# A change to a kernel

A Trainium2 kernel in Tile for eight cores. Each change is traced through the code before it is run; then its result is given, and at the end why.

## The inputs

From the reference program:

~~~python
kernel_name = 'mk_hybrid_d1_jaxref_r8_4175bf'
~~~

The reference program's inputs, by name, type and shape, before any split over the cores:

~~~text
L0_attn_a_x: bfloat16 [16, 256, 128]
L0_attn_a_w_in: bfloat16 [384, 128]
L0_attn_a_b_in: bfloat16 [384]
L0_attn_a_w_out: bfloat16 [128, 128]
L0_attn_a_b_out: bfloat16 [128]
L0_attn_b_W_x: bfloat16 [128, 96]
L0_attn_b_W_dt: bfloat16 [64, 128]
L0_attn_b_b_dt: bfloat16 [128]
L0_attn_b_A_log: bfloat16 [128, 16]
L0_attn_b_D: bfloat16 [128]
L0_attn_b_W_out: bfloat16 [128, 128]
L0_attn_b_b_out: bfloat16 [128]
L0_ffn_gate_w: bfloat16 [128, 8]
L0_ffn_w1: bfloat16 [8, 128, 512]
L0_ffn_w2: bfloat16 [8, 512, 128]
~~~

## The kernel

This version passes the check below.

~~~python
import concourse.bass as bass
from concourse import mybir
BF = mybir.dt.bfloat16
F32 = mybir.dt.float32
F32R = mybir.dt.float32r
ALU = mybir.AluOpType
ACT = mybir.ActivationFunctionType
NB = 2
L = 256
D = 128
NE = 8
NS = 16
EPS_LN = 1e-5
EPS_SCAN = 1e-12
def input_shard_spec():
    return {"L0_attn_a_x": (("core_a", "core_b", "hbm"), None, None)}
def kernel(tc, ins, outs):
    nc = tc.nc
    out = outs[0]
    ts_ = nc.vector.tensor_scalar
    with tc.sbuf_pool(name="const", bufs=1) as cp, tc.sbuf_pool(name="work", bufs=2) as wp, \
            tc.psum_pool(name="psum", bufs=1) as pp:
        def ps(tag, shape, dt, bufs):
            return pp.tile(shape, dt, name=tag, tag=tag, bufs=bufs)
        def ps_f(shape, dt=F32):
            return ps("fm", shape, dt, 1)
        def ps_s(shape, dt=F32):
            return ps("sm", shape, dt, 1)
        nc.scalar.preload_act_table_set("natural_log_exp_and_others")
        dma = nc.sync.dma_start
        x_sb = cp.tile([128, NB, 2, D], BF, name="x_sb")
        dma(out=x_sb[:].rearrange("p b i d -> p b (i d)"),
            in_=ins["L0_attn_a_x"][:, :, :].rearrange("b (p i) d -> p b (i d)", i=2))
        wo = cp.tile([128, D], BF, name="wo")
        dma(out=wo[:], in_=ins["L0_attn_a_w_out"][:, :])
        wv = cp.tile([128, D], BF, name="wv")
        dma(out=wv[:], in_=ins["L0_attn_a_w_in"][:, :].rearrange("(h c) d -> h c d", c=24)[:, 16:24, :])
        bv = cp.tile([128, 1], BF, name="bv")
        dma(out=bv[:], in_=ins["L0_attn_a_b_in"][:].rearrange("(h c one) -> h c one", c=24, one=1)[:, 16:24, :])
        bo = cp.tile([1, D], BF, name="bo")
        dma(out=bo[:], in_=ins["L0_attn_a_b_out"][:].rearrange("(o d) -> o d", o=1))
        gw_bf = cp.tile([128, NE], BF, name="gw_bf")
        dma(out=gw_bf[:], in_=ins["L0_ffn_gate_w"][:, :])
        w1 = cp.tile([128, NE, 512], BF, name="w1")
        w2 = cp.tile([128, NE, 4, D], BF, name="w2")
        w1v = ins["L0_ffn_w1"][:, :, :].rearrange("e d f -> d e f")
        w2v = ins["L0_ffn_w2"][:, :, :].rearrange("e (p k) d -> p e k d", k=4)
        for q in range(2):
            dma(out=w1[:, 4 * q:4 * q + 4], in_=w1v[:, 4 * q:4 * q + 4])
            dma(out=w2[:, 4 * q:4 * q + 4], in_=w2v[:, 4 * q:4 * q + 4])
        alog = cp.tile([128, NS], BF, name="alog")
        dma(out=alog[:], in_=ins["L0_attn_b_A_log"][:, :])
        wx = cp.tile([128, 96], BF, name="wx")
        dma(out=wx[:], in_=ins["L0_attn_b_W_x"][:, :])
        wdt = cp.tile([64, D], BF, name="wdt")
        dma(out=wdt[:], in_=ins["L0_attn_b_W_dt"][:, :])
        bdt = cp.tile([128, 1], BF, name="bdt")
        dma(out=bdt[:], in_=ins["L0_attn_b_b_dt"][:].rearrange("(d o) -> d o", o=1))
        dsk = cp.tile([128, 1], BF, name="dsk")
        dma(out=dsk[:], in_=ins["L0_attn_b_D"][:].rearrange("(d o) -> d o", o=1))
        wout = cp.tile([128, D], BF, name="wout")
        dma(out=wout[:], in_=ins["L0_attn_b_W_out"][:, :])
        bout = cp.tile([1, D], BF, name="bout")
        dma(out=bout[:], in_=ins["L0_attn_b_b_out"][:].rearrange("(o d) -> o d", o=1))
        ones = cp.tile([128, D], BF, name="ones")
        nc.vector.memset(ones[:], 1.0)
        onesf = cp.tile([128, L], F32, name="onesf")
        nc.vector.memset(onesf[:], 1.0)
        ident = cp.tile([128, 128], BF, name="ident")
        nc.gpsimd.affine_select(out=ident[:], in_=ones[:], pattern=[[-1, 128]], compare_op=ALU.is_equal,
                                fill=0.0, base=0, channel_multiplier=1)
        identf = cp.tile([128, 128], F32, name="identf")
        nc.vector.tensor_copy(identf[:], ident[:])
        tri = cp.tile([128, 128], BF, name="tri")
        nc.gpsimd.affine_select(out=tri[:], in_=ones[:], pattern=[[1, 128]], compare_op=ALU.is_ge,
                                fill=0.0, base=0, channel_multiplier=-1)
        eps_ln = cp.tile([128, 1], F32, name="eps_ln")
        nc.vector.memset(eps_ln[:], EPS_LN)
        eps_sc = cp.tile([128, 1], F32, name="eps_sc")
        nc.vector.memset(eps_sc[:], EPS_SCAN)
        one_c = cp.tile([128, 1], F32, name="one_c")
        nc.vector.memset(one_c[:], 1.0)
        gw = cp.tile([128, NE], F32, name="gw")
        nc.vector.tensor_copy(gw[:], gw_bf[:])
        p = ps_s([128, 128], BF)
        nc.tensor.transpose(p[:], wo[:], ident[:])
        woT = cp.tile([128, D], BF, name="woT")
        nc.vector.tensor_copy(woT[:], p[:])
        p = ps_s([128, 128])
        nc.tensor.matmul(p[:], wv[:], woT[:], start=True, stop=True)
        wc = cp.tile([128, D], BF, name="wc")
        nc.vector.tensor_copy(wc[:], p[:])
        p = ps_s([1, D])
        nc.tensor.matmul(p[:], bv[:], woT[:], start=True, stop=True)
        bc = cp.tile([1, D], BF, name="bc")
        nc.vector.tensor_add(bc[:], p[:], bo[:])
        def norm_coefs(src, nm):
            st = wp.tile([128, 2, 6], F32, name=f"st_{nm}", bufs=1)
            mv = wp.tile([128, 2, 2], F32, name=f"mv_{nm}", bufs=1)
            for i in range(2):
                nc.vector.bn_stats(st[:, i], src[:, i])
                nc.vector.bn_aggr(mv[:, i], st[:, i])
            rs = wp.tile([128, 2], F32, name=f"rs_{nm}", bufs=1)
            nc.scalar.activation(rs[:], mv[:, :, 1], ACT.Ln, bias=eps_ln[:])
            nc.scalar.activation(rs[:], rs[:], ACT.Exp, scale=-0.5)
            return mv, rs
        def layernorm(src, nm, dt):
            mv, rs = norm_coefs(src, nm)
            xn = wp.tile([128, 2, D], dt, name=f"xn_{nm}", bufs=1)
            for i in range(2):
                ts_(xn[:, i], src[:, i], mv[:, i, 0:1], rs[:, i:i + 1], op0=ALU.subtract, op1=ALU.mult)
            return xn
        def to_feature_major(xn, nm, dt, pool):
            p = pool([128, 2, 128], dt)
            for i in range(2):
                nc.tensor.transpose(p[:, i], xn[:, i], (ident if dt == BF else identf)[:])
            xt = wp.tile([128, L], dt, name=f"xt_{nm}", bufs=1)
            nc.vector.tensor_copy(xt[:].rearrange("d (p i) -> d i p", i=2), p[:])
            return xt
        def tok(xt, i):
            return xt.rearrange("d (p i) -> d p i", i=2)[:, :, i]
        def stage_attn(b):
            x = x_sb[:, b]
            xn = layernorm(x, f"a{b}", BF)
            xt = to_feature_major(xn, f"a{b}", BF, ps_s)
            p = ps_s([128, 2, D])
            for i in range(2):
                nc.tensor.matmul(p[:, i], tok(xt[:], i), wc[:], start=True, stop=False)
                nc.tensor.matmul(p[:, i], ones[0:1, :], bc[:], start=False, stop=True)
            x1 = wp.tile([128, 2, D], F32, name=f"x1_{b}", bufs=1)
            nc.vector.tensor_add(x1[:], x, p[:])
            return x1
        def stage_ffn(src, nm, pat, dst):
            xn = layernorm(src, nm, F32)
            xt = to_feature_major(xn, nm, F32, ps_f)
            lg = ps_f([128, 2, NE])
            for i in range(2):
                nc.tensor.matmul(lg[:, i], tok(xt[:], i), gw[:], start=True, stop=True)
            top = wp.tile([128, 2, 8], F32, name="top")
            for i in range(2):
                nc.vector.max(top[:, i], lg[:, i])
            el = wp.tile([128, 2, NE], F32, name="el")
            nc.vector.tensor_tensor(el[:], lg[:], top[:, :, 0:1].to_broadcast([128, 2, NE]), op=ALU.subtract)
            msk = wp.tile([128, 2, NE], F32, name="msk")
            nc.vector.tensor_tensor(msk[:], lg[:], top[:, :, 1:2].to_broadcast([128, 2, NE]), op=ALU.is_ge)
            nc.scalar.activation(el[:], el[:], ACT.Exp)
            nc.vector.tensor_mul(el[:], el[:], msk[:])
            den = wp.tile([128, 2], F32, name="den")
            nc.vector.reduce_sum(den[:], el[:], axis=mybir.AxisListType.X)
            nc.vector.reciprocal(den[:], den[:])
            cw = wp.tile([128, 2, NE], BF, name="cw")
            nc.vector.tensor_mul(cw[:], el[:], den[:][:, :, None].to_broadcast([128, 2, NE]))
            yield
            xs = wp.tile([128, NE, L], BF, name="xs")
            h = wp.tile([128, NE, 4, L], BF, name="h")
            acc = ps("acc", [128, 2, D], F32, 1)
            k = 0
            for e2 in range(NE // 2):
                cb = ps_f([128, 2, L])
                for j in range(2):
                    for i in range(2):
                        e = 2 * e2 + j
                        nc.tensor.matmul(tok(cb[:, j], i), cw[:, i, e:e + 1].to_broadcast([128, 128]), ident[:],
                                         start=True, stop=True)
                nc.vector.tensor_tensor(xs[:, 2 * e2:2 * e2 + 2], cb[:], xt[:][:, None, :].to_broadcast([128, 2, L]),
                                        op=ALU.mult)
                for j in range(2):
                    e = 2 * e2 + j
                    w1e = w1[:, e].rearrange("d (p k) -> d p k", k=4)
                    for k2 in range(2):
                        hp = ps("h", [128, 2, L], F32, 3)
                        for kk in range(2):
                            nc.tensor.matmul(hp[:, kk], w1e[:, :, 2 * k2 + kk], xs[:, e], start=True, stop=True)
                        dsth = h[:, e, 2 * k2:2 * k2 + 2]
                        if pat[k % len(pat)] == "A":
                            nc.scalar.activation(dsth, hp[:], ACT.Relu)
                        else:
                            nc.vector.tensor_scalar_max(dsth, hp[:], 0.0)
                        k += 1
                    for kk in range(4):
                        for i in range(2):
                            nc.tensor.matmul(acc[:, i], tok(h[:, e, kk], i), w2[:, e, kk],
                                             start=(e == 0 and kk == 0 and i == 0),
                                             stop=(e == NE - 1 and kk == 3), skip_group_check=True)
                    yield
            nc.vector.tensor_add(dst[:], src[:], acc[:])
        diag_a = cp.tile([128, NS, 128], F32R, name="diag_a")
        def prep_scan():
            ea = cp.tile([128, NS], F32, name="ea")
            nc.scalar.activation(ea[:], alog[:], ACT.Exp)
            for n in range(NS):
                nc.gpsimd.tensor_scalar(diag_a[:, n], identf[:], ea[:, n:n + 1], -1.0, op0=ALU.mult, op1=ALU.mult)
            p = ps_s([64, 128], BF)
            nc.tensor.transpose(p[:], wx[:, 0:64], ident[:])
            wxt = cp.tile([64, 128], BF, name="wxt")
            nc.vector.tensor_copy(wxt[:], p[:])
            p = ps_s([128, 128])
            nc.tensor.matmul(p[:], wxt[:], wdt[:], start=True, stop=True)
            wxd = cp.tile([128, 128], BF, name="wxd")
            nc.vector.tensor_copy(wxd[:], p[:])
            bdtf = cp.tile([128, 1], F32, name="bdtf")
            nc.vector.tensor_copy(bdtf[:], bdt[:])
            dskf = cp.tile([128, 1], F32, name="dskf")
            nc.vector.tensor_copy(dskf[:], dsk[:])
            return wxd, bdtf, dskf
        def stage_scan(b, src, x3, wxd, bdtf, dskf):
            u = layernorm(src, f"s{b}", BF)
            ut = to_feature_major(u, f"s{b}", BF, ps_s)
            dp = ps_s([128, L])
            nc.tensor.matmul(dp[:], wxd[:], ut[:], start=True, stop=True)
            bcp = ps_s([128, 2, 32])
            for k in range(2):
                nc.tensor.matmul(bcp[:, k], ut[:, k * 128:(k + 1) * 128], wx[:, 64:96], start=True, stop=True)
            ab = wp.tile([128, L], F32, name="ab")
            nc.scalar.activation(ab[:], dp[:], ACT.Abs, bias=bdtf[:])
            re = wp.tile([128, L], F32, name="re")
            ts_(re[:], dp[:], bdtf[:], 0.0, op0=ALU.add, op1=ALU.max)
            nc.scalar.activation(ab[:], ab[:], ACT.Exp, scale=-1.0)
            nc.scalar.activation(ab[:], ab[:], ACT.Ln, bias=one_c[:])
            dl = wp.tile([128, L], F32, name="dl")
            nc.vector.tensor_add(dl[:], ab[:], re[:])
            bcs = wp.tile([128, 2, 32], F32, name="bcs")
            nc.vector.tensor_copy(bcs[:], bcp[:])
            yield
            sc = wp.tile([128, L + 1], F32, name="sc")
            nc.vector.memset(sc[:, L:L + 1], 0.0)
            nc.vector.tensor_tensor_scan(sc[:, 0:L][:, ::-1], onesf[:], dl[:][:, ::-1], 0.0, op0=ALU.mult, op1=ALU.add)
            sr = wp.tile([128, L], F32R, name="sr")
            nc.vector.tensor_copy(sr[:], sc[:, 1:L + 1])
            dut = wp.tile([128, L], BF, name="dut")
            nc.vector.tensor_mul(dut[:], dl[:], ut[:])
            dup = ps_s([128, 2, 128], BF)
            for k in range(2):
                nc.tensor.transpose(dup[:, k], dut[:, k * 128:(k + 1) * 128], ident[:])
            du = wp.tile([128, 2, 128], BF, name="du")
            nc.vector.tensor_copy(du[:], dup[:])
            W = wp.tile([128, 2, NS, 128], BF, name="W")
            for k in range(2):
                for g in range(2):
                    s = slice(8 * g, 8 * g + 8)
                    nc.gpsimd.tensor_tensor(
                        W[:, k, s], du[:, k][:, None, :].to_broadcast([128, 8, 128]),
                        bcs[:, k, s][:, :, None].to_broadcast([128, 8, 128]), op=ALU.mult)
            yield
            P = wp.tile([128, 2, NS, 128], BF, name="P")
            PW = wp.tile([128, 2, NS, 128], BF, name="PW")
            X = wp.tile([128, 2, NS, 128], BF, name="X")
            yf = wp.tile([128, L], BF, name="yf")
            uD = wp.tile([128, L], F32, name="uD")
            ts_(uD[:], ut[:], dskf[:], None, op0=ALU.mult)
            for k in range(2):
                for g in range(4):
                    zp = ps("sc", [128, 4, 128], F32, 2)
                    nc.tensor.matmul(zp[:], sr[:, k * 128:(k + 1) * 128], diag_a[:, 4 * g:4 * g + 4],
                                     start=True, stop=True)
                    nc.scalar.activation(P[:, k, 4 * g:4 * g + 4], zp[:], ACT.Exp)
                    if g == 1:
                        yield
                yield
                R = wp.tile([128, NS, 128], BF, name="R")
                for g in range(2):
                    s = slice(8 * g, 8 * g + 8)
                    lp = wp.tile([128, 8, 128], F32, name="lp")
                    nc.scalar.activation(lp[:], P[:, k, s], ACT.Ln, bias=eps_sc[:])
                    nc.scalar.activation(R[:, s], lp[:], ACT.Exp, scale=-1.0)
                    nc.vector.tensor_mul(PW[:, k, s], P[:, k, s], W[:, k, s])
                    yield
                dc = wp.tile([128, NS, 128], BF, name="dc")
                for n in range(NS):
                    nc.gpsimd.tensor_scalar(dc[:, n], ident[:], bcs[:, k, 16 + n:17 + n], 1.0, op0=ALU.mult,
                                            op1=ALU.mult)
                for g in range(4):
                    s = slice(4 * g, 4 * g + 4)
                    np_ = ps("sc", [128, 4, 128], F32, 2)
                    if k == 1:
                        nc.tensor.matmul(np_[:], ones[:], PW[:, 0, s], start=True, stop=False)
                    nc.tensor.matmul(np_[:], tri[:], PW[:, k, s], start=(k == 0), stop=True)
                    nc.vector.tensor_mul(X[:, k, s], np_[:], R[:, s])
                    if g % 2:
                        yield
                yp = ps_s([128, 128])
                for n in range(NS):
                    nc.tensor.matmul(yp[:], X[:, k, n], dc[:, n], start=(n == 0), stop=(n == NS - 1))
                nc.vector.tensor_add(yf[:, k * 128:(k + 1) * 128], yp[:], uD[:, k * 128:(k + 1) * 128])
            op_ = ps_s([128, 2, D])
            for i in range(2):
                nc.tensor.matmul(op_[:, i], tok(yf[:], i), wout[:], start=True, stop=False)
                nc.tensor.matmul(op_[:, i], ones[0:1, :], bout[:], start=False, stop=True)
            nc.vector.tensor_add(x3[:], src[:], op_[:])
        def stage_out(b, mine):
            every = wp.tile([128, 8, 2 * D], BF, name=f"every{b}", bufs=1)
            with tc.collective(replica_groups=[list(range(8))], shared_outs=[every[:]], sems=1) as cc:
                (recv,) = cc.sems
                cc.remote_dma_broadcast_einops(every[:], mine[:].rearrange("p i d -> p (i d)"), remote_sem=recv,
                                               repeat="R p f -> S p R f")
                cc.wait_inc(recv, 16, acquire=[every[:]])
            ov = out[:, :, :].rearrange("(r two) (p i) d -> two p r (i d)", two=2, i=2)
            nc.sync.dma_start(out=ov[b], in_=every[:])
        def new_x2(b):
            return wp.tile([128, 2, D], F32, name=f"x2_{b}", bufs=1)
        def new_o(b):
            return wp.tile([128, 2, D], BF, name=f"o_{b}", bufs=1)
        def new_x3(b):
            return wp.tile([128, 2, D], F32, name=f"x3_{b}", bufs=1)
        def run(*gens):
            gens = list(gens)
            while gens:
                for g in list(gens):
                    if next(g, gens) is gens:
                        gens.remove(g)
        x2 = [new_x2(b) for b in range(NB)]
        x3 = [new_x3(b) for b in range(NB)]
        o = [new_o(b) for b in range(NB)]
        x1 = [stage_attn(0)]
        run(stage_ffn(x1[0], "f0", "AAD", x2[0]))
        x1.append(stage_attn(1))
        sp = prep_scan()
        run(stage_scan(0, x2[0], x3[0], *sp), stage_ffn(x1[1], "f1", "AAAAAAAD", x2[1]))
        run(stage_scan(1, x2[1], x3[1], *sp), stage_ffn(x3[0], "g0", "AAAAAAAD", o[0]))
        stage_out(0, o[0])
        run(stage_ffn(x3[1], "g1", "AAD", o[1]))
        stage_out(1, o[1])
~~~

## The check

Each version is built for the chip and then run in the instruction-level simulator with its race detector on. The run must end, and the outputs must be finite and agree with the reference within bounds. A version can fail by a data race, a semaphore race, a deadlock, NaN or inf, wrong values, a read of memory that it has not written, or a refusal by the build. The simulator fills memory that was never written with NaN and refuses most reads of bytes that still belong to an earlier tile. Tile gives a tile its slot at its first write; tiles of one tag take their slots in the order in which the code first writes them, while other ready work may be reordered; a deadlock over slots is found when the kernel is built. The race detector takes semaphore waits and drains, with what follows from them, as order. Queue order serves between TensorE's matmuls and transposes, except in the row-tile case below; on another engine it does not order a compute instruction's write after an earlier compute instruction's read, whatever the distance. It also counts as data races, when nothing orders them, two engines on one PSUM bank and 32-partition quadrant, reads included; two matmuls from different row tiles of one tiling mode into one bank and quadrant; and two Pool instructions in which different Q7 cores both read or both write the same 16 partitions, the cores being counted from each operand's start partition. A wait on an engine's compute instruction covers its earlier compute instructions. Most reads of SBUF or PSUM bytes last written under another tensor's name are refused, padding included.

## Change 1, to the kernel above

~~~diff
--- before.py
+++ after.py
@@ -19,7 +19,8 @@
     out = outs[0]
     ts_ = nc.vector.tensor_scalar
     with tc.sbuf_pool(name="const", bufs=1) as cp, tc.sbuf_pool(name="work", bufs=2) as wp, \
-            tc.psum_pool(name="psum", bufs=1) as pp:
+            tc.psum_pool(name="psum", bufs=1) as pp, \
+            tc.manual_schedule(engines={mybir.EngineType.Pool}):
         def ps(tag, shape, dt, bufs):
             return pp.tile(shape, dt, name=tag, tag=tag, bufs=bufs)
         def ps_f(shape, dt=F32):
@@ -41,6 +42,12 @@
         dma(out=bo[:], in_=ins["L0_attn_a_b_out"][:].rearrange("(o d) -> o d", o=1))
         gw_bf = cp.tile([128, NE], BF, name="gw_bf")
         dma(out=gw_bf[:], in_=ins["L0_ffn_gate_w"][:, :])
+        alog = cp.tile([128, NS], BF, name="alog")
+        dma(out=alog[:], in_=ins["L0_attn_b_A_log"][:, :])
+        wx = cp.tile([128, 96], BF, name="wx")
+        dma(out=wx[:], in_=ins["L0_attn_b_W_x"][:, :])
+        wdt = cp.tile([64, D], BF, name="wdt")
+        dma(out=wdt[:], in_=ins["L0_attn_b_W_dt"][:, :])
         w1 = cp.tile([128, NE, 512], BF, name="w1")
         w2 = cp.tile([128, NE, 4, D], BF, name="w2")
         w1v = ins["L0_ffn_w1"][:, :, :].rearrange("e d f -> d e f")
@@ -48,12 +55,6 @@
         for q in range(2):
             dma(out=w1[:, 4 * q:4 * q + 4], in_=w1v[:, 4 * q:4 * q + 4])
             dma(out=w2[:, 4 * q:4 * q + 4], in_=w2v[:, 4 * q:4 * q + 4])
-        alog = cp.tile([128, NS], BF, name="alog")
-        dma(out=alog[:], in_=ins["L0_attn_b_A_log"][:, :])
-        wx = cp.tile([128, 96], BF, name="wx")
-        dma(out=wx[:], in_=ins["L0_attn_b_W_x"][:, :])
-        wdt = cp.tile([64, D], BF, name="wdt")
-        dma(out=wdt[:], in_=ins["L0_attn_b_W_dt"][:, :])
         bdt = cp.tile([128, 1], BF, name="bdt")
         dma(out=bdt[:], in_=ins["L0_attn_b_b_dt"][:].rearrange("(d o) -> d o", o=1))
         dsk = cp.tile([128, 1], BF, name="dsk")
@@ -64,6 +65,8 @@
         dma(out=bout[:], in_=ins["L0_attn_b_b_out"][:].rearrange("(o d) -> o d", o=1))
         ones = cp.tile([128, D], BF, name="ones")
         nc.vector.memset(ones[:], 1.0)
+        wsrc = cp.tile([128, 512], BF, name="wsrc")
+        nc.vector.memset(wsrc[:], 1.0)
         onesf = cp.tile([128, L], F32, name="onesf")
         nc.vector.memset(onesf[:], 1.0)
         ident = cp.tile([128, 128], BF, name="ident")
@@ -144,12 +147,11 @@
             msk = wp.tile([128, 2, NE], F32, name="msk")
             nc.vector.tensor_tensor(msk[:], lg[:], top[:, :, 1:2].to_broadcast([128, 2, NE]), op=ALU.is_ge)
             nc.scalar.activation(el[:], el[:], ACT.Exp)
-            nc.vector.tensor_mul(el[:], el[:], msk[:])
+            cw = wp.tile([128, 2, NE], BF, name="cw")
+            nc.vector.tensor_mul(cw[:], el[:], msk[:])
             den = wp.tile([128, 2], F32, name="den")
-            nc.vector.reduce_sum(den[:], el[:], axis=mybir.AxisListType.X)
+            nc.vector.reduce_sum(den[:], cw[:], axis=mybir.AxisListType.X)
             nc.vector.reciprocal(den[:], den[:])
-            cw = wp.tile([128, 2, NE], BF, name="cw")
-            nc.vector.tensor_mul(cw[:], el[:], den[:][:, :, None].to_broadcast([128, 2, NE]))
             yield
             xs = wp.tile([128, NE, L], BF, name="xs")
             h = wp.tile([128, NE, 4, L], BF, name="h")
@@ -183,7 +185,9 @@
                                              start=(e == 0 and kk == 0 and i == 0),
                                              stop=(e == NE - 1 and kk == 3), skip_group_check=True)
                     yield
-            nc.vector.tensor_add(dst[:], src[:], acc[:])
+            for i in range(2):
+                nc.vector.scalar_tensor_tensor(dst[:, i], acc[:, i], den[:, i:i + 1], src[:, i], op0=ALU.mult,
+                                               op1=ALU.add)
         diag_a = cp.tile([128, NS, 128], F32R, name="diag_a")
         def prep_scan():
             ea = cp.tile([128, NS], F32, name="ea")
@@ -235,12 +239,16 @@
             du = wp.tile([128, 2, 128], BF, name="du")
             nc.vector.tensor_copy(du[:], dup[:])
             W = wp.tile([128, 2, NS, 128], BF, name="W")
+            dc = wp.tile([128, 2, NS, 128], BF, name="dc")
             for k in range(2):
                 for g in range(2):
                     s = slice(8 * g, 8 * g + 8)
                     nc.gpsimd.tensor_tensor(
                         W[:, k, s], du[:, k][:, None, :].to_broadcast([128, 8, 128]),
                         bcs[:, k, s][:, :, None].to_broadcast([128, 8, 128]), op=ALU.mult)
+                for n in range(NS):
+                    nc.gpsimd.tensor_scalar(dc[:, k, n], ident[:], bcs[:, k, 16 + n:17 + n], 1.0, op0=ALU.mult,
+                                            op1=ALU.mult)
             yield
             P = wp.tile([128, 2, NS, 128], BF, name="P")
             PW = wp.tile([128, 2, NS, 128], BF, name="PW")
@@ -265,10 +273,6 @@
                     nc.scalar.activation(R[:, s], lp[:], ACT.Exp, scale=-1.0)
                     nc.vector.tensor_mul(PW[:, k, s], P[:, k, s], W[:, k, s])
                     yield
-                dc = wp.tile([128, NS, 128], BF, name="dc")
-                for n in range(NS):
-                    nc.gpsimd.tensor_scalar(dc[:, n], ident[:], bcs[:, k, 16 + n:17 + n], 1.0, op0=ALU.mult,
-                                            op1=ALU.mult)
                 for g in range(4):
                     s = slice(4 * g, 4 * g + 4)
                     np_ = ps("sc", [128, 4, 128], F32, 2)
@@ -280,7 +284,7 @@
                         yield
                 yp = ps_s([128, 128])
                 for n in range(NS):
-                    nc.tensor.matmul(yp[:], X[:, k, n], dc[:, n], start=(n == 0), stop=(n == NS - 1))
+                    nc.tensor.matmul(yp[:], X[:, k, n], dc[:, k, n], start=(n == 0), stop=(n == NS - 1))
                 nc.vector.tensor_add(yf[:, k * 128:(k + 1) * 128], yp[:], uD[:, k * 128:(k + 1) * 128])
             op_ = ps_s([128, 2, D])
             for i in range(2):
@@ -311,12 +315,19 @@
         x2 = [new_x2(b) for b in range(NB)]
         x3 = [new_x3(b) for b in range(NB)]
         o = [new_o(b) for b in range(NB)]
+        warm = ps("acc", [128, 512], F32, 1)
+        for _ in range(24):
+            nc.tensor.matmul(warm[:], ones[:], wsrc[:], start=True, stop=True)
         x1 = [stage_attn(0)]
-        run(stage_ffn(x1[0], "f0", "AAD", x2[0]))
+        f = [stage_ffn(x1[0], "f0", "AAD", x2[0])]
+        next(f[0])
         x1.append(stage_attn(1))
+        run(f[0])
         sp = prep_scan()
-        run(stage_scan(0, x2[0], x3[0], *sp), stage_ffn(x1[1], "f1", "AAAAAAAD", x2[1]))
-        run(stage_scan(1, x2[1], x3[1], *sp), stage_ffn(x3[0], "g0", "AAAAAAAD", o[0]))
+        run(stage_ffn(x1[1], "f1", "AAAAAAAD", x2[1]))
+        run(stage_scan(0, x2[0], x3[0], *sp))
+        run(stage_scan(1, x2[1], x3[1], *sp))
+        run(stage_ffn(x3[0], "g0", "AAAAAAAD", o[0]))
         stage_out(0, o[0])
         run(stage_ffn(x3[1], "g1", "AAD", o[1]))
         stage_out(1, o[1])
~~~

### Trace

**Step 1. The hunks in order.**
- `tc.manual_schedule(engines={mybir.EngineType.Pool})` is entered: Pool order.
- The loads of `alog`, `wx`, `wdt` move ahead of `w1`/`w2`.
- `wsrc` [128, 512] BF is a new const tile with a memset.
- `cw` becomes the unnormalised masked exponential; `den` sums `cw`.
- The residual add becomes two `scalar_tensor_tensor` instructions on `acc`, `den`, `src`.
- `dc` grows to [128, 2, NS, 128], is written beside `W`, and is read as `dc[:, k, n]`.
- The driver gains 24 matmuls into `warm` (tag `acc`), advances `f[0]` once before `stage_attn(1)`, and runs later generators singly.

**Step 2. Pool order.** Does the written order on Pool wait on something later? The printed `nc.gpsimd` work is `ident`, `tri`, sixteen `diag_a` slices, then for scan 0 `W[:, 0]` (g 0, 1), `dc[:, 0, 0..15]`, `W[:, 1]`, `dc[:, 1, 0..15]`, then the same for scan 1. `diag_a` needs `identf` and `ea`; `ea` needs only the `alog` load. `W` needs `du` and `bcs`, both written earlier in the text. Scans 0 and 1 take the two slots of `W` and of `dc`, so no third tile waits. Every dependence points backwards, so no cycle follows. What else the collective places on Pool is not printed.

**Step 3. The moved loads.** All three tiles are still written under their own names before `prep_scan` or `stage_scan` reads them. Only their issue order changes.

**Step 4. The gating arithmetic.** Is dropping the normalisation legal? `cw` = exp(l − max)·mask is non-negative, with 1 at the top entry, so `den`, the sum of at least one 1, is positive and its reciprocal finite. `xs` = cw·xt; Relu is positively homogeneous, so each expert's contribution to `acc` is scaled by its `cw`, and a final factor 1/sum on each token gives the old result. `reduce_sum` reads BF and writes F32 `den`, so the accumulating output is not low precision. Summing the rounded `cw` also makes the used weights sum to one.

**Step 5. The final instruction.** In `scalar_tensor_tensor(dst[:, i], acc[:, i], den[:, i:i + 1], src[:, i], ...)` the token layout agrees: partition p and index i name the same token in `acc`, `den` and `src`. The Trainium skill page "PSUM — Partial Sum Buffer" allows one tensor input from PSUM to a VectorE instruction; only `acc` is there, and `src` and the pointer scalar are in SBUF at partition 0. `dst` is F32 for x2 and BF for `o`, both in SBUF. `den` has two slots: f0 and f1 take them, g0 waits for f0's final read, which is earlier in the text. That closes.

**Step 6. `warm`.** Is [128, 512] F32 one bank? 512·4 = 2048 bytes, yes. Banks are fm 1, sm 1, acc 1, h 3, sc 2, total 8, as before. All 24 matmuls have `start=True`, contract 128 partitions, and read `ones` and `wsrc`, both memset earlier. Nothing reads `warm`; f0's `acc` follows it in the same slot, and its first matmul (e=0, kk=0, i=0) again has `start=True`, clearing the bank's bits. Both writers are TensorE, with a full-array tile, so queue order holds. It closes.

**Step 7. The driver.** `next(f[0])` runs to the yield after `cw`; `stage_attn(1)` then takes its `sm` slots, and `run(f[0])` finishes. f0 holds `xt` under its own name, and its `lg` in fm is finished. Scan 0 reads x2[0], written by f0; scan 1 reads x2[1], written by f1, which precedes it; g0 reads x3[0] and g1 x3[1], each after its writer. `stage_out(0)` follows g0. Single slots of sm, fm and acc are held by one generator at a time.

**Step 8. `dc` reads.** For k=0, n=0 the matmul reads `dc[:, 0, 0]`, built from `bcs[:, 0, 16:17]`; a middle trip k=0, n=8 uses column 24; for k=1, n=15 `dc[:, 1, 15]` uses `bcs[:, 1, 31:32]`, the last of 32 columns. All 32 slices are written. Every Pool operand starts at partition 0, so each Q7 core serves the same partitions throughout.

**Step 9. SBUF space.** `dc` goes from 2·4096 to 2·8192 bytes and `wsrc` adds 1024: growth 9216 bytes. Does it still fit? Bytes per partition, small tiles padded to 32.

Const:
- `x_sb` 1024, `wo` 256, `wv` 256, `bv` 32, `bo` 256, `gw_bf` 32: 1856.
- `alog` 32, `wx` 192, `wdt` 256: 2336.
- `w1` 8192, `w2` 8192: 18720.
- `bdt`, `dsk` 64, `wout` 256, `bout` 256, `ones` 256, `wsrc` 1024: 20576.
- `onesf` 1024, `ident` 256, `identf` 512, `tri` 256, three constants 96, `gw` 32: 22752.
- `woT`, `wc`, `bc` 768, `diag_a` 8192, `ea` 64, `wxt`, `wxd` 512, `bdtf`, `dskf` 64: 32352.

Work with bufs=1:
- Eight sets of st/mv/rs at 128: 1024.
- `xn`: four at 512 and four at 1024, 6144; `xt` the same, 6144.
- x1, x2, x3: 6144; `o` 1024; `every` 2·4096 = 8192.
- Sum 28672.

Work with two slots:
- `top`, `el`, `msk` 384, `den`, `cw` 128: 512.
- `xs` 8192, `h` 32768: 40960.
- `ab`, `re`, `dl` 6144, `bcs` 512, `sc` 2112, `sr` 2048, `dut` 1024, `du` 1024: 12864.
- `W` 16384, `dc` 16384, `P`, `PW`, `X` 49152: 81920.
- `yf` 1024, `uD` 2048, `R` 8192, `lp` 8192: 19456.
- Sum 155712.

The whole is 32352 + 28672 + 155712 = 216736 bytes. The Trainium skill's page "SBUF — State Buffer" gives 224 KiB active less 16 KiB of descriptor scratch, about 208 KiB, which is 212992. The excess is 3744 bytes. Without the 9216 bytes the sum is 207520, which fits with 5472 to spare. Padding contributes under 1 KiB, so it does not decide the matter.

**Step 10. Is any tag counted twice?** Each two-slot tag is used by at least two stages, under one `name` from one line, so names share slots. Both pools stay open to the end, and `bufs=2` on `work` is unchanged. No printed line frees a tag early. The sum stands.

**Step 11. Weighing.** Order, values, PSUM and operands all close. The enlarged `dc` in two slots plus `wsrc` pushes the pools 3744 bytes past the usable partition, and that would be met at allocation, before any instruction runs. The forecast is a refusal by the build for lack of SBUF space. The residual doubt is whether the builder holds the full 16 KiB back in this kernel, which no printed line shows.

Verdict before the run: the build refuses it (chance of passing: 25 in 100).

### Result

The version was refused by the build.

~~~text
ValueError: Not enough space for pool "work" with 180.0625 kb per partition, max_allocated=0 in MemoryType.SB. There was 176.25 kb per partition left
Pool allocated at kernel.py:45
~~~

## Why change 1 failed

Another version passed the same check. Against the failing version:

~~~diff
--- before.py
+++ after.py
@@ -250,18 +250,18 @@
                     nc.gpsimd.tensor_scalar(dc[:, k, n], ident[:], bcs[:, k, 16 + n:17 + n], 1.0, op0=ALU.mult,
                                             op1=ALU.mult)
             yield
-            P = wp.tile([128, 2, NS, 128], BF, name="P")
             PW = wp.tile([128, 2, NS, 128], BF, name="PW")
-            X = wp.tile([128, 2, NS, 128], BF, name="X")
             yf = wp.tile([128, L], BF, name="yf")
             uD = wp.tile([128, L], F32, name="uD")
             ts_(uD[:], ut[:], dskf[:], None, op0=ALU.mult)
             for k in range(2):
+                P = wp.tile([128, NS, 128], BF, name="P")
+                X = wp.tile([128, NS, 128], BF, name="X")
                 for g in range(4):
                     zp = ps("sc", [128, 4, 128], F32, 2)
                     nc.tensor.matmul(zp[:], sr[:, k * 128:(k + 1) * 128], diag_a[:, 4 * g:4 * g + 4],
                                      start=True, stop=True)
-                    nc.scalar.activation(P[:, k, 4 * g:4 * g + 4], zp[:], ACT.Exp)
+                    nc.scalar.activation(P[:, 4 * g:4 * g + 4], zp[:], ACT.Exp)
                     if g == 1:
                         yield
                 yield
@@ -269,9 +269,9 @@
                 for g in range(2):
                     s = slice(8 * g, 8 * g + 8)
                     lp = wp.tile([128, 8, 128], F32, name="lp")
-                    nc.scalar.activation(lp[:], P[:, k, s], ACT.Ln, bias=eps_sc[:])
+                    nc.scalar.activation(lp[:], P[:, s], ACT.Ln, bias=eps_sc[:])
                     nc.scalar.activation(R[:, s], lp[:], ACT.Exp, scale=-1.0)
-                    nc.vector.tensor_mul(PW[:, k, s], P[:, k, s], W[:, k, s])
+                    nc.vector.tensor_mul(PW[:, k, s], P[:, s], W[:, k, s])
                     yield
                 for g in range(4):
                     s = slice(4 * g, 4 * g + 4)
@@ -279,12 +279,12 @@
                     if k == 1:
                         nc.tensor.matmul(np_[:], ones[:], PW[:, 0, s], start=True, stop=False)
                     nc.tensor.matmul(np_[:], tri[:], PW[:, k, s], start=(k == 0), stop=True)
-                    nc.vector.tensor_mul(X[:, k, s], np_[:], R[:, s])
+                    nc.vector.tensor_mul(X[:, s], np_[:], R[:, s])
                     if g % 2:
                         yield
                 yp = ps_s([128, 128])
                 for n in range(NS):
-                    nc.tensor.matmul(yp[:], X[:, k, n], dc[:, k, n], start=(n == 0), stop=(n == NS - 1))
+                    nc.tensor.matmul(yp[:], X[:, n], dc[:, k, n], start=(n == 0), stop=(n == NS - 1))
                 nc.vector.tensor_add(yf[:, k * 128:(k + 1) * 128], yp[:], uD[:, k * 128:(k + 1) * 128])
             op_ = ps_s([128, 2, D])
             for i in range(2):
~~~

The message says that pool "work" needs 180.0625 KiB per partition with 176.25 left: 184384 against 180480 bytes, 3904 too many. The rule, from the message and the code: `work` keeps `bufs=2` slots per tag unless `bufs=1` is given, and all of them must fit in what `const` leaves.

Two added lines take more space, and the first alone is enough to fail. `dc = wp.tile([128, 2, NS, 128], BF, name="dc")` is 8192 bytes instead of 4096 per slot, so 8192 more in `work`. `wsrc = cp.tile([128, 512], BF, name="wsrc")` takes 1024 from what is left. Without `wsrc` alone, 184384 would still face 181504, 2880 too many. Without both, `work` needs 176192 and 181504 are left, which fits by 5312. That is how the first kernel holds the same full-size `P`, `PW` and `X`.

The repair leaves `dc` and `wsrc` alone. It moves `P` and `X` into the k loop as `[128, NS, 128]`, 4096 bytes a slot, saving 2·2·4096 = 16384. `work` becomes 168000 bytes, 164.0625 KiB, and fits. This is a cure: the space is truly no longer needed.

On a chip. The build refuses this version, so no program exists and nothing reaches a chip.

The trace in hindsight. The forecast was right. Step 9 decided it: its `work` sum, 28672 + 155712 = 184384 bytes, is the message's 180.0625 KiB exactly.

Step 9's "The excess is 3744 bytes" is false: it is 3904. "5472 to spare" is likewise 5312. Step 11's "3744 bytes past the usable partition" repeats the first of these errors. Recounting `const` gives 32352 again; if the limit is the skill page's 212992, the 176.25 KiB left imply 32512, so 160 bytes are taken by something not printed.

Step 11's doubt whether the 16 KiB scratch is held back is settled in effect: the space left is within 160 bytes of that assumption. The build stopped at allocation.

To carry over. When a change widens a tile in a pool with `bufs=2`, count the growth once per slot, add growth in the other SBUF pools, and sum every tag in bytes against about 208 KiB per partition.
